# A change to a kernel

A Trainium2 kernel in raw Bass. Each change is traced through the code before it is run; then its result is given, and at the end why.

## The kernel

This version passes the check below. Parts that the changes do not touch are left out, as marked.

~~~python
from collections import namedtuple
from contextlib import ExitStack
import concourse.bass as bass
from concourse import mybir
ALU = mybir.AluOpType
ACT = mybir.ActivationFunctionType
AX = mybir.AxisListType
F32 = mybir.dt.float32
F16 = mybir.dt.float16
BF16 = mybir.dt.bfloat16
I32 = mybir.dt.int32
B, C, H, W = 2, 256, 64, 64
N = H * W
CT = C // 128
HEADS, D = 8, 32
G = 4
NG = HEADS // G
CH = 512
NC = N // CH
JT = N // 128
CM = C // 4
M = N // 4
MT = M // 128
LP = G * CH // 128
EPS = 1e-5
QS = 16.0
MW = 1024.0
MW1 = 256.0
SCORE1 = 1.0 / (QS * QS)
PS = 1024.0
WS = 256.0
# ... lines 32 to 48 stand in the diff
TERMS = [(0, 0), (0, 1), (1, 0)]
SIDES = [("g", c, k) for c in range(NC) for k in range(CT)] + [("gt", m, 0) for m in range(MT)]
SIDES.insert(16, ("turn", 0, 0))
TURNED = SIDES.index(("turn", 0, 0))
FIRST = 3
# ... lines 54 to 60 stand in the diff
    x_v = x.rearrange("b (t p) n -> b p t n", p=128)
    out_v = out.rearrange("b (t p) n -> b p t n", p=128)
    with ExitStack() as root:
        used = {}
        def unique(name):
            used[name] = used.get(name, 0) + 1
            return name if used[name] == 1 else f"{name}_{used[name]}"
        def sb(ctx, name, shape, dt=F32):
            return ctx.enter_context(nc.sbuf_tensor(unique(name), shape, dt))
        def sem(ctx, name):
            return ctx.enter_context(nc.semaphore(unique(name)))
        scores6 = root.enter_context(nc.psum_tensor("scores6", [128, 6 * CH], F32))
        bank = [scores6[:, i * 3 * CH:(i + 1) * 3 * CH] for i in range(2)]
        psOL = root.enter_context(nc.psum_tensor("psOL", [128, 2 * CH], F32))
        psO, psL = psOL[:, 0:CH], psOL[:, CH:2 * CH]
        def slot(i):
            return scores6[:, (i % 6) * CH:(i % 6 + 1) * CH]
        wq = [sb(root, f"wq_{n}", [128, CT, 3 * C], F16) for n in ("hi", "lo")]
        wp_sb = sb(root, "wp_sb", [128, CT, C])
        cw = [sb(root, f"cw_{n}", [128, CT, CM + CM + C], F16) for n in ("hi", "lo")]
# ... lines 81 to 83 left out
        ident = sb(root, "ident", [128, 128])
        ones = sb(root, "ones", [128, D])
        spread = sb(root, "spread", [64, 128])
        X = sb(root, "X", [128, CT, N])
        O = sb(root, "O", [128, CT, N])
        heads = sb(root, "heads", [128, 128], BF16)
        worst = sb(root, "worst", [1, B * NG + 1])
        safe = sb(root, "safe", [1, 1], I32)
        L = sb(root, "L", [128, CH])
        Ls = sb(root, "Ls", [128, NG, NC, LP])
        bound = sb(root, "bound", [128, 4])
        arena = sb(root, "arena", [128, 32 * KB])
        def view(at, shape, dt=F32):
            size = 4 if dt == F32 else 2
# ... lines 98 to 119 stand in the diff
        s_w = sem(root, "s_w")
        s_zero = sem(root, "s_zero")
        s_sp = sem(root, "s_sp")
        s_id = sem(root, "s_id")
        s_hd = sem(root, "s_hd")
# ... lines 125 to 139 left out
        def load_x(sp, b, c):
            cs = slice(c * CH, (c + 1) * CH)
            sp.dma_start(X[:, :, cs], x_v[b, :, :, cs]).then_inc(s_x[c], 16)
        def end_phase(sems):
            with nc.Block() as block:
                @block.gpsimd
                def _(pool):
                    for s in sems[0::5]:
                        pool.sem_clear(s)
                @block.vector
                def _(dve):
                    for s in sems[1::5]:
                        dve.sem_clear(s)
                @block.scalar
                def _(act):
# ... lines 155 to 164 left out
        def keep_busy(bank, times):
            for _ in range(times):
                nc.tensor.matmul(bank, wq[0][:, 0, 0:128], wq[0][:, 0, 0:CH], start=True, stop=True)
# ... lines 168 to 200 left out
        def scalar_setup(act):
            act.wait_ge(s_wq, 16)
            nc.scalar.activation(wq[0][:], wq32, ACT.Copy, scale=WS).then_inc(s_wqs, 1)
        def scalar_weights(act):
            act.wait_ge(s_w, LOADED)
            nc.scalar.activation(cw[0][:], cw32, ACT.Copy, scale=WS).then_inc(s_cw, 1)
# ... lines 207 to 209 left out
        def vector_weights(dve):
            dve.wait_ge(s_w, LOADED)
            nc.vector.tensor_scalar(sA[:, :, 0], col[:, :, 5], EPS, None, ALU.add).then_inc(s_bn, 1)
# ... lines 213 to 215 left out
            nc.vector.scalar_tensor_tensor(out=cw[1][:], in0=cw32, scalar=WS, in1=cw[0][:],
                                           op0=ALU.mult, op1=ALU.subtract).then_inc(s_cw, 1)
        def vector_deviation(dve):
            dve.wait_ge(s_sq0, 1)
            nc.vector.tensor_tensor(sA[:, :, 1], sA[:, :, 0], col[:, :, 2], ALU.mult).then_inc(s_bn, 1)
            nc.vector.tensor_tensor(col[:, :, 6], col[:, :, 1], col[:, :, 4], ALU.subtract).then_inc(s_bn, 1)
            dve.wait_ge(s_bn, 4)
            nc.vector.tensor_tensor(col[:, :, 7], col[:, :, 6], sA[:, :, 1], ALU.mult).then_inc(s_bn, 1)
            dve.wait_ge(s_bn, 5)
            nc.vector.tensor_tensor(sA[:, :, 2], col[:, :, 7], col[:, :, 3], ALU.add).then_inc(s_bn, 1)
            nc.vector.tensor_scalar(sA[:, :, 3], sA[:, :, 1], 1.0 / (PS * QS), None, ALU.mult).then_inc(s_bn, 1)
            dve.wait_ge(s_bn, 7)
        def projection(g):
            s_mm = sem(root, f"s_mm_{g}")
            s_ev = sem(root, f"s_ev_{g}")
            s_hi = sem(root, f"s_hi_{g}")
            s_xh = sem(root, f"s_xh_{g}")
            s_xl = sem(root, f"s_xl_{g}")
            s_sq = sem(root, f"s_sqr_{g}")
# ... lines 235 to 240 stand in the diff
                def unit(c, k):
                    w = 3 * c + k
                    if w >= 6:
                        pe.wait_ge(s_ev, c - 1)
                    outs = slice(k * C + g * 128, k * C + (g + 1) * 128)
                    for n, (wp, xp) in enumerate(((0, Xh), (1, Xh), (0, Xl))):
                        if n == 0:
                            pe.wait_ge(s_xh, c + 1)
                        if n == 2 and c == 0 and k == 0 and between:
                            between(pe)
                        if n == 2:
                            pe.wait_ge(s_xl, c + 1)
                        for t in range(CT):
                            last = nc.tensor.matmul(slot(w), wq[wp][:, t, outs], xp[:, t, c * CH:(c + 1) * CH],
                                                    start=(n == 0 and t == 0), stop=(n == 2 and t == CT - 1))
                    last.then_inc(s_mm, 1)
                def value_unit(c):
                    if c >= 2:
                        pe.wait_ge(s_ve, c - 1)
                    for r in range(4):
                        js = slice((4 * c + r) * 128, (4 * c + r + 1) * 128)
                        for t in range(CT):
                            for n, (xp, wp) in enumerate(((Xh, 0), (Xh, 1), (Xl, 0))):
                                last = nc.tensor.matmul(
# ... lines 265 to 267 left out
                    last.then_inc(s_vm, 1)
# ... lines 269 to 274 left out
            def scalar(act, loaded, room, q_free):
                def high(c):
                    cs = slice(c * CH, (c + 1) * CH)
                    if loaded:
                        act.wait_ge(s_x[c], loaded)
                    nc.scalar.activation(Xh[:, :, cs], X[:, :, cs], ACT.Copy, scale=QS).then_inc(s_xh, 1)
                if room:
# ... lines 282 to 298 stand in the diff
            def vector(dve, between):
                def largest(c):
                    dve.wait_ge(s_sq, c + 1)
                    if c >= 2:
                        dve.wait_ge(s_nx, c - 1)
                    nc.vector.tensor_tensor(most, most if c >= 2 else sq[0], sq[c % 2], ALU.max).then_inc(s_nx, 1)
                def low(c):
                    cs = slice(c * CH, (c + 1) * CH)
                    dve.wait_ge(s_xh, c + 1)
                    nc.vector.scalar_tensor_tensor(out=Xl[:, :, cs], in0=X[:, :, cs], scalar=QS, in1=Xh[:, :, cs],
                                                   op0=ALU.mult, op1=ALU.subtract).then_inc(s_xl, 1)
                low(0)
# ... lines 311 to 333 stand in the diff
            s_pv = sem(root, f"s_pv_{g}")
            s_add = sem(root, f"s_add_{g}")
            s_sum = sem(root, f"s_sum_{g}")
            s_o_free = sem(root, f"s_o_free_{g}")
            s_l_free = sem(root, f"s_l_free_{g}")
            s_out = sem(root, f"s_out_{g}")
            s_inv = sem(root, f"s_inv_{g}")
# ... lines 341 to 421 stand in the diff
                sums_of_acc(pe, NC - 1)
            def slot_free(act, m):
                c, j = divmod(m, JT)
                act.wait_ge(s_pv, m + 1)
                if j in SUM_D:
                    for k in range(2):
                        act.wait_ge(s_dma[k], 16 * (c * len(SUM_D) + SUM_D.index(j) + 1))
# ... lines 429 to 484 stand in the diff
            def vector_end(dve):
                sums_out(dve, NC - 1)
            def gpsimd(pool, clean):
                for c in range(NC):
                    if c == 2 and clean:
                        pool.wait_ge(s_out, 16)
# ... lines 491 to 500 stand in the diff
                                elif ahead:
                                    pool.wait_ge(ahead.signals["sum"], NC * 2 - 1)
                                nc.gpsimd.dma_start(dst, src).then_inc(s_dma[k], 16)
                            else:
                                pool.wait_ge(s_dma[k], 16 * (c * len(SUM_D) + i))
                                nc.gpsimd.dma_start(dst, src, accum_op=ALU.add).then_inc(s_dma[k], 16)
                for k in range(2):
                    pool.wait_ge(s_dma[k], 16 * NC * len(SUM_D))
                pool.dma_reset(range(s_dma[0].num, s_dma[1].num + 1))
            def sync(sp, b, following=None):
                for c in range(NC):
# ... lines 512 to 526 stand in the diff
            R1 = view(0, (1, 1, N))[:, 0, 0]
            Rr = R1[0:64, :]
            Yh = view(16 * KB, (1, CT, N), F16)[:, 0]
            Yl = view(32 * KB, (1, CT, N), F16)[:, 0]
# ... lines 531 to 549 stand in the diff
            PB = view(LATE + 18 * KB, (1, 1, M), F16)[:, 0, 0]
            GTh = view(LATE + 20 * KB, (1, MT, C), F16)[:, 0]
            GTl = view(LATE + 24 * KB, (1, MT, C), F16)[:, 0]
            z = view(LATE + 28 * KB, (1, 2, CH))[:, 0]
            res = view(LATE + 32 * KB, (1, 2, CH))[:, 0]
            Rb = [junk[:, k, :].rearrange("p (g n) -> p g n", n=CH) for k in range(2)] + [z, res]
# ... lines 556 to 562 left out
            s_mm = sem(root, "s_mm1")
            s_ev = sem(root, "s_ev1")
# ... lines 565 to 569 left out
            s_hi = sem(root, "s_hi1")
# ... lines 571 to 585 left out
            s_tr = sem(root, "s_tr")
# ... lines 587 to 597 left out
            ROWS = [0, 1, NC - 1, NC]
# ... lines 599 to 601 left out
            HALF = JT // 2
# ... lines 603 to 631 left out
            def tensor(pe, b, between):
# ... lines 633 to 643 left out
                def project(c, t):
# ... lines 645 to 648 left out
                    for k in range(CT):
                        last = nc.tensor.matmul(slot(u % 4), wp_sb[:, k, t * 128:(t + 1) * 128],
                                                O[:, k, c * CH:(c + 1) * CH], start=(k == 0), stop=(k == CT - 1))
                    last.then_inc(s_mm, 1)
                def theta_phi(c):
# ... lines 654 to 659 left out
                    for n, (w, y) in enumerate(terms):
                        last = nc.tensor.matmul(slot(4 + c % 2), w, y, start=(n == 0), stop=(n == len(terms) - 1))
                    last.then_inc(s_tp, 1)
                def side(s):
                    kind, x, k = SIDES[s]
# ... lines 665 to 668 left out
                    if kind == "g":
# ... lines 670 to 673 left out
                        for n, (w, y) in enumerate(terms):
                            last = nc.tensor.matmul(side_bank(s), w, y, start=(n == 0), stop=(n == len(terms) - 1))
                    elif kind == "gt":
                        pe.wait_ge(s_gp, CT * x + CT)
                        for t in range(CT):
                            last = nc.tensor.matmul(side_bank(s)[:, 0:C], Gp[:, t, x * 128:(x + 1) * 128],
                                                    ww_sb[:, t, :], start=(t == 0), stop=(t == CT - 1))
                    else:
                        pe.wait_ge(s_mb, HALF)
                        last = nc.tensor.transpose(side_bank(s)[0:HALF, 0:128], stat[:, 0, 0:HALF], ident[:, :])
                    last.then_inc(s_side, 1)
                if b == 0:
# ... lines 686 to 692 stand in the diff
                    between(pe)
                    keep_busy(slot(0), 4)
                for c in range(NC):
                    if c + 1 in BY_PE:
                        broadcast(c + 1)
                    for t in range(CT):
                        project(c, t)
# ... lines 700 to 709 left out
                for i in range(JT):
                    for s in SIDES_AT[i]:
                        side(s)
                    if i == 0:
                        pe.wait_ge(s_ev, CT * NC)
# ... lines 715 to 718 left out
                    if i == JT - 4:
                        pe.wait_ge(s_lo, NC)
                        pe.wait_ge(s_hi, 2 * NC)
# ... lines 722 to 724 left out
                    for k in range(M // CH):
                        ks = slice(k * CH, (k + 1) * CH)
                        nc.tensor.matmul(two_banks(i)[:, ks], TA[:, its], PA[:, ks], start=True, stop=False)
                        last = nc.tensor.matmul(two_banks(i)[:, ks], TB[:, its], PB[:, ks],
                                                start=False, stop=True)
                    last.then_inc(s_s0, 1)
                def scores(c, p, k):
                    o = NE * p + k
                    for r in range(SZ[k]):
                        m = slice((3 * k + r) * 128, (3 * k + r + 1) * 128)
                        dst = bank[o % 2][:, r * CH:(r + 1) * CH]
                        nc.tensor.matmul(dst, PA[:, m], TA[:, bass.ds(c * CH, CH)], start=True, stop=False)
                        last = nc.tensor.matmul(dst, PB[:, m], TB[:, bass.ds(c * CH, CH)],
                                                start=False, stop=True)
                    last.then_inc(s_s, 1)
# ... lines 740 to 1005 left out
            def sync(sp, b, dram, following):
                def rows(k):
                    cs = slice(ROWS[k] * CH, ROWS[k + 1] * CH)
                    for g in range(NG):
                        sp.dma_start(Rr[32 * g:32 * g + G, cs], r_dram[dram, g * G:(g + 1) * G, cs]).then_inc(s_rc[k], 16)
                if b is not None:
                    sp.wait_ge(behind.signals["l_free"], NC)
                for n in BUFFERS:
                    spread_rows(sp, dram, n)
                sp.wait_ge(s_rec, 1)
                for g in range(NG):
                    sp.dma_start(r_dram[dram, g * G:(g + 1) * G, N - CH:N], Ls[:, g, NC - 1, :]).then_inc(s_back, 16)
                sp.wait_ge(s_back, 16 * NG)
                rows(2)
                for n in range(len(BUFFERS), len(BY_DMA)):
                    sp.wait_ge(s_norm, BY_DMA[n - len(BUFFERS)] + 1)
                    spread_rows(sp, dram, n)
                sp.dma_start(ww_sb, ww.rearrange("(t p) o -> p t o", p=128)).then_inc(s_ww, 16)
                sp.wait_ge(s_ww, 16)
                sp.wait_ge(s_free, TURNED + 1)
                sp.dma_start(TB[CM:CM + 1, 0:N // 2], m16T[:, 0, :]).then_inc(s_row, 16)
                sp.wait_ge(s_t, 1)
                sp.dma_start(TB[CM:CM + 1, N // 2:N], m16T[:, 1, :]).then_inc(s_row, 16)
                sp.wait_ge(s_t, 2)
                sp.dma_start(r1_dram[dram, 0:1, :].rearrange("a (i n) -> (a i) n", n=128), sumT).then_inc(s_r1, 16)
                sp.wait_ge(s_r1, 16)
                sp.dma_start(R1, r1_dram[dram, 0:1, :].broadcast_to([128, N])).then_inc(s_r1, 16)
                sp.wait_ge(s_row, 32)
                for c in range(NC):
                    for t in range(CT):
                        sp.wait_ge(s_res, c * 2 + t + 1)
                        sp.dma_start(out_v[dram, :, t, c * CH:(c + 1) * CH], res[:, t, :]).then_inc(s_st, 16)
                    if following is not None:
                        load_x(sp, following, c)
                sp.wait_ge(s_st, 16 * (CT * NC + 1))
# ... lines 1041 to 1050 left out
        project = [projection(g) for g in range(NG)]
# ... lines 1052 to 1065 left out
        with nc.Block() as block:
# ... lines 1067 to 1100 left out
            def _(dve):
# ... lines 1102 to 1117 left out
                nc.vector.tensor_reduce(worst[:, B * NG:B * NG + 1], worst[:, 0:B * NG], AX.X, ALU.max).then_inc(s_bn, 1)
# ... lines 1119 to 1123 left out
            def _(pool):
# ... lines 1125 to 1128 left out
                    layer1.gpsimd(pool, b, clean_first if b + 1 < B else None)
            @block.sync
            def _(sp):
                sync_setup(sp)
                for b in range(B):
# ... lines 1134 to 1143 stand in the diff
        def general(b):
            with ExitStack():
                for g in range(NG):
                    with nc.Block() as block:
                        @block.tensor
                        def _(pe):
                            project[g].tensor(pe, None)
                        @block.scalar
                        def _(act):
                            project[g].scalar(act, 16 if g == 0 else None, None, None)
                        @block.vector
                        def _(dve):
                            project[g].vector(dve, None)
                        @block.sync
                        def _(sp):
# ... lines 1159 to 1164 stand in the diff
                        Kst = view(RING_AT + 8 * KB, (1, 1, N), F16)[:, 0, 0]
                        Pg = view(RING_AT + 16 * KB, (1, 2, CH))[:, 0]
                        rec = view(RING_AT + 20 * KB, (1, 1, CH))[:, 0, 0]
                        mp = view(RING_AT + 22 * KB, (1, JT, 2))[:, 0]
                        mcol = view(RING_AT + 23 * KB, (1, 1, JT))[:, 0, 0]
                        mrow = view(RING_AT + 23 * KB + 128, (1, 1, 128), F16)[0:JT, 0, 0]
                        one = view(RING_AT + 23 * KB + 512, (1, 1, JT))[:, 0, 0]
                        s_st = sem(c2, "s_gst")
# ... lines 1173 to 1179 left out
                        for h in range(G):
                            rows = slice(h * D, (h + 1) * D)
                            with nc.Block() as block:
                                @block.gpsimd
                                def _(pool):
                                    pool.sem_inc(s_m, 1)
                                @block.vector
                                def _(dve):
                                    nc.vector.memset(Qst[96:128, :], 0.0)
                                    nc.vector.memset(Kst[96:128, :], 0.0).then_inc(s_set, 1)
                                    dve.wait_ge(s_set, 1)
                                    nc.vector.memset(Kst[96:97, :], MW)
                                    nc.vector.memset(L[:], 1.0)
                                    nc.vector.memset(Ls[:, g, NC - 1, :], 1.0)
                                    nc.vector.memset(one, 1.0).then_inc(s_set, 1)
                                    with dve.Fori(0, JT) as it:
                                        for k in range(2):
                                            dve.wait_ge(s_s, it * 2 + k + 1)
                                            nc.vector.tensor_reduce(mp[:, bass.ds(it, 1), k], scores6[:, 0:4 * CH],
                                                                    AX.X, ALU.max).then_inc(s_m, 1)
                                    dve.wait_ge(s_m, 2 * JT + 1)
                                    nc.vector.tensor_reduce(mcol[:, :], mp, AX.X, ALU.max).then_inc(s_t, 1)
# ... lines 1202 to 1208 stand in the diff
                                            for c in range(4):
                                                last = nc.tensor.matmul(
                                                    scores6[:, c * CH:(c + 1) * CH], Qst[0:96, bass.ds(it * 128, 128)],
                                                    Kst[0:96, (4 * k + c) * CH:(4 * k + c + 1) * CH], start=True, stop=True)
                                            last.then_inc(s_s, 1)
                                    pe.wait_ge(s_t, 1)
                                    nc.tensor.transpose(psL[0:JT, 0:128], mcol[:, :], ident[:, :]).then_inc(s_t, 1)
                                @block.scalar
                                def _(act):
                                    act.wait_ge(s_t, 2)
# ... lines 1219 to 1233 stand in the diff
                                def _(pool):
                                    pool.sem_inc(s_t, 2)
                                    pool.sem_inc(s_p, 2)
                                @block.tensor
                                def _(pe):
                                    with pe.Fori(0, NC) as c:
                                        for j in range(JT):
                                            pe.wait_ge(s_p, c * JT + j + 1)
                                            nc.tensor.matmul(scores6[:, (j % 2) * CH:(j % 2 + 1) * CH],
                                                             Kst[:, j * 128:(j + 1) * 128],
                                                             Qst[:, bass.ds(c * CH, CH)], start=True, stop=True
# ... lines 1245 to 1253 left out
                                def _(act):
                                    with act.Fori(0, NC) as c:
                                        for j in range(JT):
                                            act.wait_ge(s_s, c * JT + j + 1)
                                            act.wait_ge(s_t, c * JT + j + 1)
                                            nc.scalar.activation(Pg[:, j % 2, :], scores6[:, (j % 2) * CH:(j % 2 + 1) * CH],
                                                                 ACT.Exp, scale=SCORE).then_inc(s_p, 1)
                                @block.vector
                                def _(dve):
                                    dve.sem_inc(s_o, 1)
                                    with dve.Fori(0, NC) as c:
                                        dve.wait_ge(s_t, (c + 1) * JT + 2)
                                        nc.vector.reciprocal(rec[rows, :], psL[rows, :]).then_inc(s_rec, 1)
# ... lines 1267 to 1301 left out
    def stacked(*names):
        return _np.stack([_np.asarray(inputs[f"L1_conv_{name}"]) for name in names], axis=1)
# ... lines 1304 to 1319 left out
~~~

## The check

Each version is built for the chip and then run in the instruction-level simulator with its race detector on. The run must end, and the outputs must be finite and agree with the reference within bounds. A version can fail by a data race, a semaphore race, a deadlock, NaN or inf, wrong values, a read of memory that it has not written, or a refusal by the build. The simulator fills memory that was never written with NaN and refuses most reads of bytes that still belong to an earlier tile.

## Change 1, to the kernel above

~~~diff
--- before.py
+++ after.py
@@ -32,17 +32,24 @@
 YS = 1.0 / (QS * WS)
 LIMIT = 60.0
 SCORE = 1.0 / (QS * QS * float(D) ** 0.5)
-RING = 8
-LAG = 2
+GROUP = 3
+RING = 24
 SUM_D = [2, 6, 9, 13, 16, 20, 23, 27]
 SUM_V = [j for j in range(JT) if j not in SUM_D]
 ADDS = len(SUM_V) - 1
-PV_FROM = 2
-PV_MORE = [8, 14, 20, 26]
+UNITS = NC * JT * G
+GROUPS = -(-UNITS // GROUP)
+def group_size(k):
+    return min(GROUP, UNITS - k * GROUP)
+def exps_through(c, j):
+    return ((c * JT + j) * G + G - 1) // GROUP + 1
 def adds_through(j):
     return max(1, sum(1 for t in SUM_V if t <= j) - 1)
-def halves_by(i):
-    return sum(3 if k in PV_MORE else 2 for k in range(PV_FROM, i + 1))
+def halves_by(k):
+    if k == GROUPS - 1:
+        return 2 * NC * JT
+    halves = min(k * GROUP // 2, 2 * (min((k + 1) * GROUP, UNITS) // G))
+    return halves - (halves % (2 * JT) in (1, 2 * JT - 1))
 BY_DMA = [3, 4, 5, 6]
 BY_PE = [c for c in range(NC) if c not in BY_DMA]
 BUFFERS = range(4)
@@ -54,7 +61,7 @@
 SIDES_AT = [[] for _ in range(JT)]
 for _s in range(FIRST, len(SIDES)):
     SIDES_AT[(_s - FIRST) * (JT - 1) // (len(SIDES) - FIRST)].append(_s)
-assert SUM_V[:2] == [0, 1] and halves_by(JT - 1) == 2 * JT and JT % RING == 0
+assert SUM_V[:2] == [0, 1] and RING % GROUP == 0 and RING % G == 0
 Part = namedtuple("Part", "tensor tensor_end scalar vector vector_end gpsimd sync sems signals")
 KB = 1024
 def conv_seq(nc, x, wqkv, wproj, gw, tw, pw, ww, vectors, biases, out, r_dram, r1_dram):
@@ -98,22 +105,25 @@
             flat = arena[:, at // 4:(at + size * shape[0] * shape[1] * shape[2]) // 4]
             flat = flat if dt == F32 else flat.bitcast(dt)
             return flat.rearrange("p (a b c) -> p a b c", b=shape[1], c=shape[2])
-        RING_AT = 48 * KB
+        SECOND_AT = 48 * KB
+        RING_AT = 56 * KB
         LATE = 82 * KB
-        Q = view(0, (1, 2, N), F16)[:, 0]
-        K = view(16 * KB, (1, 2, N), F16)[:, 0]
-        V = view(32 * KB, (1, JT, G * D))[:, 0]
-        QK = view(0, (2, 2, N), F16)
-        Xh = view(RING_AT, (1, CT, N), F16)[:, 0]
-        Xl = view(RING_AT + 16 * KB, (1, CT, N), F16)[:, 0]
-        sq = [view(80 * KB + 2 * KB * k, (1, 2, CH), BF16)[:, 0] for k in range(2)]
-        most = view(84 * KB, (1, 2, CH), BF16)[:, 0]
-        top = view(86 * KB, (1, 1, CH), BF16)[:, 0, 0]
-        P = view(RING_AT, (1, RING * G, CH))[:, 0]
-        acc = view(RING_AT + 64 * KB, (1, G, CH))[:, 0]
-        accD = view(RING_AT + 72 * KB, (1, G, CH))[:, 0]
-        wq32 = view(RING_AT + 40 * KB, (1, CT, 3 * C))[:, 0]
-        cw32 = view(RING_AT + 48 * KB, (1, CT, CM + CM + C))[:, 0]
+        SUMS_AT = RING_AT + 2 * KB * RING
+        KS = view(0, (1, G, N), F16)[:, 0]
+        QS2 = [view(32 * KB + 4 * KB * k, (1, G, CH), F16)[:, 0] for k in range(2)]
+        V = view(40 * KB, (1, JT, G * D))[:, 0]
+        Xl = view(RING_AT, (1, CT, N), F16)[:, 0]
+        sq = [view(RING_AT + 16 * KB + 2 * KB * k, (1, 2, CH), BF16)[:, 0] for k in range(2)]
+        most = view(RING_AT + 20 * KB, (1, 2, CH), BF16)[:, 0]
+        top = view(RING_AT + 22 * KB, (1, 1, CH), BF16)[:, 0, 0]
+        staged = [view(RING_AT + 24 * KB + 4 * KB * k, (2, 2, CH), F16) for k in range(2)]
+        Xh = view(RING_AT + 32 * KB, (1, CT, N), F16)[:, 0]
+        P = view(RING_AT, (1, RING, CH))[:, 0]
+        acc = [view(SUMS_AT + 8 * KB * k, (1, G, CH))[:, 0] for k in range(2)]
+        accD = view(SUMS_AT + 16 * KB, (1, G, CH))[:, 0]
+        wq32 = view(SUMS_AT, (1, CT, 3 * C))[:, 0]
+        cw32 = view(SUMS_AT + 8 * KB, (1, CT, CM + CM + C))[:, 0]
+        q_dram = nc.dram_tensor("q_parts", (2, 128, N), F16, kind="Internal").ap()
         tw_sb, pw_sb, gw_sb = cw32[:, 0, 0:CM], cw32[:, :, CM:2 * CM], cw32[:, :, 2 * CM:]
         s_wq = sem(root, "s_wq")
         s_wqs = sem(root, "s_wqs")
@@ -235,6 +245,9 @@
             s_nx = sem(root, f"s_nx_{g}")
             s_vm = sem(root, f"s_vm_{g}")
             s_ve = sem(root, f"s_ve_{g}")
+            s_st = [sem(root, f"s_stacked{k}_{g}") for k in range(2)]
+            def stacked(c):
+                return 16 * (1 + 6 * G + (1 + 3 * G) * (c // 2))
             def both_units(c):
                 return scores6[:, 3 * c % 6 * CH:(3 * c % 6 + 2) * CH].rearrange("p (k n) -> p k n", n=CH)
             def tensor(pe, between):
@@ -282,17 +295,19 @@
                     room(act)
                 high(0)
                 for c in range(NC):
-                    cs = slice(c * CH, (c + 1) * CH)
                     if c + 1 < NC:
                         high(c + 1)
                     act.wait_ge(s_mm, 2 * c + 2)
                     if c == 0 and q_free:
                         act.wait_ge(*q_free)
-                    nc.scalar.activation(QK[:, :, 0, cs], both_units(c), ACT.Copy, scale=1.0 / WS).then_inc(s_hi, 1)
+                    if c >= 2:
+                        act.wait_ge(s_st[c % 2], stacked(c - 2))
+                    nc.scalar.activation(staged[c % 2][:, :, 0, :], both_units(c), ACT.Copy, scale=1.0 / WS
+                                         ).then_inc(s_hi, 1)
                     if c >= 2:
                         act.wait_ge(s_nx, max(1, c - 2))
                     act.wait_ge(s_hi, c + 1)
-                    nc.scalar.activation(sq[c % 2], QK[:, :, 0, cs], ACT.Square).then_inc(s_sq, 1)
+                    nc.scalar.activation(sq[c % 2], staged[c % 2][:, :, 0, :], ACT.Square).then_inc(s_sq, 1)
                     act.wait_ge(s_vm, c + 1)
                     nc.scalar.activation(V[:, 4 * c:4 * c + 4, :].rearrange("p j n -> p (j n)"), slot(3 * c + 2),
                                          ACT.Copy, scale=1.0 / (QS * WS)).then_inc(s_ve, 1)
@@ -311,23 +326,37 @@
                 if between:
                     between(dve)
                 for c in range(NC):
-                    cs = slice(c * CH, (c + 1) * CH)
                     if c + 1 < NC:
                         low(c + 1)
                     dve.wait_ge(s_hi, c + 1)
-                    nc.vector.scalar_tensor_tensor(out=QK[:, :, 1, cs], in0=both_units(c), scalar=1.0 / WS,
-                                                   in1=QK[:, :, 0, cs], op0=ALU.mult, op1=ALU.subtract
+                    nc.vector.scalar_tensor_tensor(out=staged[c % 2][:, :, 1, :], in0=both_units(c), scalar=1.0 / WS,
+                                                   in1=staged[c % 2][:, :, 0, :], op0=ALU.mult, op1=ALU.subtract
                                                    ).then_inc(s_ev, 1)
                     if c >= 2:
                         largest(c - 1)
                 largest(NC - 1)
                 dve.wait_ge(s_nx, NC - 1)
                 nc.vector.tensor_tensor(top, most[:, 0, :], most[:, 1, :], ALU.max).then_inc(s_nx, 1)
-            sems = [s_mm, s_ev, s_hi, s_xh, s_xl, s_sq, s_nx, s_vm, s_ve]
-            signals = dict(ev=s_ev, ve=s_ve, nx=s_nx)
-            return Part(tensor, None, scalar, vector, None, None, None, sems, signals)
+            def sync(sp):
+                for c in range(NC):
+                    cs = slice(c * CH, (c + 1) * CH)
+                    sp.wait_ge(s_ev, c + 1)
+                    for h in range(G):
+                        heads_rows = slice(h * D, (h + 1) * D)
+                        for r, part in enumerate((0, 0, 1)):
+                            sp.dma_start(KS[r * D:(r + 1) * D, h, cs], staged[c % 2][heads_rows, 1, part, :]
+                                         ).then_inc(s_st[c % 2], 16)
+                        if c < 2:
+                            for r, part in enumerate((0, 1, 0)):
+                                sp.dma_start(QS2[c][r * D:(r + 1) * D, h, :], staged[c][heads_rows, 0, part, :]
+                                             ).then_inc(s_st[c], 16)
+                    sp.dma_start(q_dram[:, :, cs].rearrange("s p n -> p s n"), staged[c % 2][:, 0, :, :]
+                                 ).then_inc(s_st[c % 2], 16)
+            sems = [s_mm, s_ev, s_hi, s_xh, s_xl, s_sq, s_nx, s_vm, s_ve] + s_st
+            signals = dict(ev=s_ev, ve=s_ve, nx=s_nx, st=s_st, stacked=stacked)
+            return Part(tensor, None, scalar, vector, None, None, sync, sems, signals)
         def attention(g, ready_for, ahead):
-            s_ev, s_ve, s_nx = (ready_for.signals[n] for n in ("ev", "ve", "nx"))
+            s_ev, s_ve, s_nx, s_st, stacked = (ready_for.signals[n] for n in ("ev", "ve", "nx", "st", "stacked"))
             s_dma = [sem(root, f"s_dma{k}_{g}") for k in range(2)]
             s_ready = sem(root, f"s_ready_{g}")
             s_exp = sem(root, f"s_exp_{g}")
@@ -341,81 +370,86 @@
             s_r = sem(root, f"s_ri_{g}")
             s_b = sem(root, f"s_b_{g}")
             s_tr = sem(root, f"s_tr0_{g}")
-            lead, both = psO, psL
+            s_q = [sem(root, f"s_q{k}_{g}") for k in range(2)]
+            guard = psL
+            def both(c):
+                return (psO, psL)[c % 2]
             def sums_of_acc(pe, c):
                 pe.wait_ge(s_add, (c + 1) * ADDS)
                 for h in range(G):
-                    last = nc.tensor.matmul(both[h * D:(h + 1) * D, :], ones[:], acc[:, h, :], start=False, stop=True)
+                    last = nc.tensor.matmul(both(c)[h * D:(h + 1) * D, :], ones[:], acc[c % 2][:, h, :],
+                                            start=False, stop=True)
                 last.then_inc(s_sum, 1)
             def sums_of_dma(pe, c):
                 pe.wait_ge(s_o_free, c + 1)
                 for k in range(2):
                     pe.wait_ge(s_dma[k], 16 * len(SUM_D) * (c + 1))
                 for h in range(G):
-                    last = nc.tensor.matmul(both[h * D:(h + 1) * D, :], ones[:], accD[:, h, :], start=True, stop=False)
+                    last = nc.tensor.matmul(both(c)[h * D:(h + 1) * D, :], ones[:], accD[:, h, :],
+                                            start=True, stop=False)
                 last.then_inc(s_sum, 1)
             def tensor(pe, free):
-                def scores(c, j):
-                    cs = slice(c * CH, (c + 1) * CH)
-                    rest = bank[(c * JT + j) % 2]
-                    dst = [lead] + [rest[:, k * CH:(k + 1) * CH] for k in range(G - 1)]
-                    if c == 0 and j % 4 == 0:
-                        pe.wait_ge(s_ev, j // 4 + 1)
-                    for n, (kp, qp) in enumerate(TERMS):
-                        for h in range(G):
-                            rows = slice(h * D, (h + 1) * D)
-                            last = nc.tensor.matmul(dst[h], K[rows, kp, j * 128:(j + 1) * 128], Q[rows, qp, cs],
-                                                    start=(n == 0), stop=(n == 2))
+                def scores(k):
+                    for i in range(group_size(k)):
+                        n, h = divmod(k * GROUP + i, G)
+                        c, j = divmod(n, JT)
+                        if h == 0 and c == 0 and j % 4 == 0:
+                            pe.wait_ge(s_st[j // 4 % 2], stacked(j // 4))
+                        if h == 0 and j == 0 and c == 1:
+                            pe.wait_ge(s_st[1], stacked(1))
+                        if h == 0 and j == 0 and c >= 2:
+                            pe.wait_ge(s_q[c % 2], 48 * (c // 2))
+                        for m in range(4):
+                            last = nc.tensor.matmul(bank[k % 2][m * D:(m + 1) * D, i * CH:(i + 1) * CH],
+                                                    KS[0:3 * D, h, j * 128 + m * D:j * 128 + (m + 1) * D],
+                                                    QS2[c % 2][0:3 * D, h, :], start=True, stop=True)
                     last.then_inc(s_ready, 1)
-                def values(c, j, lo, hi):
-                    if j == 0 and lo == 0 and c:
-                        pe.wait_ge(s_l_free, c)
-                    if j == 0 and lo == 0 and c == 0:
+                def values(n, lo, hi):
+                    c, j = divmod(n, JT)
+                    if j == 0 and lo == 0 and c >= 2:
+                        pe.wait_ge(s_l_free, c - 1)
+                    if j == 0 and lo == 0 and c == 1:
                         pe.wait_ge(s_b, 3)
-                    r = (c * JT + j) % RING * G
+                    r = n * G % RING
                     for h in range(G):
-                        last = nc.tensor.matmul(both[h * D:(h + 1) * D, lo:hi], V[:, j, h * D:(h + 1) * D],
+                        last = nc.tensor.matmul(both(c)[h * D:(h + 1) * D, lo:hi], V[:, j, h * D:(h + 1) * D],
                                                 P[:, r + h, lo:hi], start=(j == 0), stop=(j == JT - 1))
                     if hi == CH:
                         last.then_inc(s_pv, 1)
                 if free:
                     pe.wait_ge(*free)
-                keep_busy(both, 7)
+                keep_busy(guard, 7)
                 pe.wait_ge(s_ev, NC - 1)
                 pe.wait_ge(s_ve, NC - 1)
-                scores(0, 0)
-                keep_busy(both, 3)
+                scores(0)
+                keep_busy(guard, 3)
                 pe.wait_ge(s_ev, NC)
                 pe.wait_ge(s_ve, NC)
-                for n in range(1, LAG):
-                    pe.wait_ge(s_exp, 2 * n - 1)
-                    scores(0, n)
-                for n in range(NC * JT):
-                    c, i = divmod(n, JT)
-                    if n + LAG < NC * JT:
-                        pe.wait_ge(s_exp, 2 * (n + LAG) - 1)
-                        scores(*divmod(n + LAG, JT))
-                    else:
-                        pe.wait_ge(s_exp, 2 * n + 2)
-                    if n == 0:
+                scores(1)
+                for k in range(GROUPS):
+                    pe.wait_ge(s_exp, k + 1)
+                    if k + 2 < GROUPS:
+                        scores(k + 2)
+                    if k == 0:
                         pe.wait_ge(s_nx, NC)
-                        nc.tensor.matmul(both, heads[:], top, start=True, stop=True).then_inc(s_tr, 1)
-                    if n == 1:
+                        nc.tensor.matmul(guard, heads[:], top, start=True, stop=True).then_inc(s_tr, 1)
+                    if k == 2:
                         pe.wait_ge(s_b, 2)
                         pe.wait_ge(s_id, 2)
-                        nc.tensor.transpose(both[0:1, 0:128], bound[:, 2:3], ident[:, :]).then_inc(s_tr, 1)
-                    if i == 0 and c:
-                        sums_of_dma(pe, c - 1)
-                    if i == 1 and c:
-                        sums_of_acc(pe, c - 1)
-                    at, end = halves_by(i - 1), halves_by(i)
+                        nc.tensor.transpose(guard[0:1, 0:128], bound[:, 2:3], ident[:, :]).then_inc(s_tr, 1)
+                    for c in range(NC - 1):
+                        if k == exps_through(c, JT - 1) + 2:
+                            sums_of_dma(pe, c)
+                        if k == exps_through(c, JT - 1) + 3:
+                            sums_of_acc(pe, c)
+                    at, end = halves_by(k - 1) if k else 0, halves_by(k)
                     while at < end:
-                        j, odd = divmod(at, 2)
+                        n, odd = divmod(at, 2)
                         if odd or at + 1 == end:
-                            values(c, j, odd * CH // 2, (odd + 1) * CH // 2)
+                            values(n, odd * CH // 2, (odd + 1) * CH // 2)
                             at += 1
                         else:
-                            values(c, j, 0, CH)
+                            values(n, 0, CH)
                             at += 2
             def tensor_end(pe):
                 sums_of_dma(pe, NC - 1)
@@ -429,56 +463,63 @@
                 else:
                     act.wait_ge(s_add, c * ADDS + adds_through(j))
             def room(act):
-                for m in range(NC * JT - RING, NC * JT - RING + 5):
+                for m in range(NC * JT - RING // G, NC * JT - RING // G + 2):
                     slot_free(act, m)
             def scalar(act):
-                for n in range(NC * JT):
-                    r = n % RING * G
-                    act.wait_ge(s_ready, n + 1)
-                    if n >= RING:
-                        slot_free(act, n - RING)
-                    nc.scalar.activation(P[:, r, :], lead, ACT.Exp, scale=SCORE).then_inc(s_exp, 1)
-                    nc.scalar.activation(P[:, r + 1:r + G, :], bank[n % 2].rearrange("p (u n) -> p u n", n=CH),
+                for k in range(GROUPS):
+                    u, size = k * GROUP, group_size(k)
+                    act.wait_ge(s_ready, k + 1)
+                    if u == 6:
+                        act.wait_ge(s_nx, NC)
+                    if u == 12:
+                        for c in (NC - 2, NC - 1):
+                            act.wait_ge(s_st[c % 2], stacked(c))
+                    for m in range(u, u + size):
+                        if m % G == 0 and m >= RING:
+                            slot_free(act, (m - RING) // G)
+                    nc.scalar.activation(P[:, u % RING:u % RING + size, :],
+                                         bank[k % 2][:, 0:size * CH].rearrange("p (u n) -> p u n", n=CH),
                                          ACT.Exp, scale=SCORE).then_inc(s_exp, 1)
             def output_out(dve, c):
                 dve.wait_ge(s_pv, (c + 1) * JT)
-                nc.vector.tensor_copy(O[:, g, c * CH:(c + 1) * CH], both).then_inc(s_o_free, 1)
+                nc.vector.tensor_copy(O[:, g, c * CH:(c + 1) * CH], both(c)).then_inc(s_o_free, 1)
             def sums_out(dve, c):
                 dve.wait_ge(s_sum, (c + 1) * 2)
                 if c:
                     dve.wait_ge(s_out, 16 * c)
                 elif ahead:
                     dve.wait_ge(ahead.signals["out"], 16 * NC)
-                nc.vector.tensor_copy(L[:], both).then_inc(s_l_free, 1)
+                nc.vector.tensor_copy(L[:], both(c)).then_inc(s_l_free, 1)
             def vector(dve, at, room):
                 dve.wait_ge(s_tr, 1)
-                nc.vector.tensor_reduce(bound[:, 0:1], both, AX.X, ALU.max).then_inc(s_b, 1)
+                nc.vector.tensor_reduce(bound[:, 0:1], guard, AX.X, ALU.max).then_inc(s_b, 1)
                 dve.wait_ge(s_b, 1)
                 nc.vector.tensor_tensor(bound[:, 2:3], bound[:, 0:1], bound[:, 0:1], ALU.mult).then_inc(s_b, 1)
                 dve.wait_ge(s_tr, 2)
-                nc.vector.tensor_reduce(worst[:, at:at + 1], both[0:1, 0:128], AX.X, ALU.max).then_inc(s_b, 1)
+                nc.vector.tensor_reduce(worst[:, at:at + 1], guard[0:1, 0:128], AX.X, ALU.max).then_inc(s_b, 1)
                 if room:
                     dve.wait_ge(*room)
                 for c in range(NC):
-                    if c:
-                        sums_out(dve, c - 1)
                     for n in range(ADDS):
+                        if n == 1 and c:
+                            sums_out(dve, c - 1)
                         j = SUM_V[n + 1]
-                        dve.wait_ge(s_exp, 2 * (c * JT + j) + 2)
-                        r = (c * JT + j) % RING * G
+                        dve.wait_ge(s_exp, exps_through(c, j))
+                        r = (c * JT + j) * G % RING
+                        new = acc[c % 2]
                         if n == 0:
-                            r0 = (c * JT + SUM_V[0]) % RING * G
+                            r0 = (c * JT + SUM_V[0]) * G % RING
                             old = P[:, r0:r0 + G, :]
                         else:
                             dve.wait_ge(s_add, c * ADDS + n)
-                            old = acc[:]
+                            old = new
                         if j == JT - 1:
-                            nc.vector.tensor_tensor(acc[:, 0:2, :], old[:, 0:2, :], P[:, r:r + 2, :], ALU.add)
+                            nc.vector.tensor_tensor(new[:, 0:2, :], old[:, 0:2, :], P[:, r:r + 2, :], ALU.add)
                             output_out(dve, c)
-                            nc.vector.tensor_tensor(acc[:, 2:G, :], old[:, 2:G, :], P[:, r + 2:r + G, :], ALU.add
+                            nc.vector.tensor_tensor(new[:, 2:G, :], old[:, 2:G, :], P[:, r + 2:r + G, :], ALU.add
                                                     ).then_inc(s_add, 1)
                         else:
-                            nc.vector.tensor_tensor(acc[:], old, P[:, r:r + G, :], ALU.add).then_inc(s_add, 1)
+                            nc.vector.tensor_tensor(new, old, P[:, r:r + G, :], ALU.add).then_inc(s_add, 1)
                         if n == ADDS // 2 and c:
                             dve.wait_ge(s_out, 16 * c)
                             nc.vector.reciprocal(Ls[:, g, c - 1:c, :], Ls[:, g, c - 1:c, :]).then_inc(s_inv, 1)
@@ -491,10 +532,10 @@
                         clean(pool)
                     for i, j in enumerate(SUM_D):
                         for k in range(2):
-                            r = (c * JT + j) % RING * G + 2 * k
+                            r = (c * JT + j) * G % RING + 2 * k
                             src = P[:, r:r + 2, :].rearrange("p h n -> p (h n)")
                             dst = accD[:, 2 * k:2 * k + 2, :].rearrange("p h n -> p (h n)")
-                            pool.wait_ge(s_exp, 2 * (c * JT + j) + 2)
+                            pool.wait_ge(s_exp, exps_through(c, j))
                             if i == 0:
                                 if c:
                                     pool.wait_ge(s_sum, c * 2 - 1)
@@ -512,15 +553,23 @@
                     if c == NC - 1:
                         sp.wait_ge(s_r, 16 * (NC - 1))
                     if c == NC - 1 and following:
-                        sp.wait_ge(s_ready, NC * JT)
+                        sp.wait_ge(s_ready, GROUPS)
                         following(sp)
                     sp.wait_ge(s_l_free, c + 1)
                     sp.dma_start(Ls[:, g, c:c + 1, :], L[0:128:D, :]).then_inc(s_out, 16)
+                    if c + 2 < NC:
+                        cs = slice((c + 2) * CH, (c + 3) * CH)
+                        sp.wait_ge(s_ready, exps_through(c, JT - 1))
+                        sp.wait_ge(s_st[c % 2], stacked(c + 2))
+                        for r, part in enumerate((0, 1, 0)):
+                            sp.dma_start(QS2[c % 2][r * D:(r + 1) * D, :, :],
+                                         q_dram[part, :, cs].rearrange("(h d) n -> d h n", d=D)
+                                         ).then_inc(s_q[c % 2], 16)
                     if c < NC - 1:
                         sp.wait_ge(s_inv, c + 1)
                         sp.dma_start(r_dram[b, g * G:(g + 1) * G, c * CH:(c + 1) * CH], Ls[:, g, c:c + 1, :]
                                      ).then_inc(s_r, 16)
-            sems = [s_ready, s_exp, s_pv, s_add, s_sum, s_o_free, s_l_free, s_out, s_inv, s_r, s_b, s_tr] + s_dma
+            sems = [s_ready, s_exp, s_pv, s_add, s_sum, s_o_free, s_l_free, s_out, s_inv, s_r, s_b, s_tr] + s_dma + s_q
             signals = dict(out=s_out, sum=s_sum, ready=s_ready, exp=s_exp, l_free=s_l_free, r=s_r, room=room)
             return Part(tensor, tensor_end, scalar, vector, vector_end, gpsimd, sync, sems, signals)
         def second_layer(behind, homes):
@@ -531,19 +580,19 @@
             Ph = view(16 * KB, (2, MT, CH), F16)
             Pl = view(32 * KB, (2, MT, CH), F16)
             P32 = O[:].rearrange("p t (m n) -> p t m n", n=CH)
-            junk = view(RING_AT, (1, 2, M))[:, 0]
-            th = view(RING_AT + 8 * KB, (1, 2, CH))[0:CM, 0]
-            ph = view(RING_AT + 12 * KB, (1, 1, M))[0:CM, 0, 0]
-            Gp = view(RING_AT + 16 * KB, (1, CT, M))[:, 0]
-            keys = view(RING_AT + 24 * KB, (1, 2, CH // 4))[0:CM, 0]
-            pooled = view(RING_AT + 25 * KB, (1, 2, CH // 4))[:, 0]
-            ww_sb = view(RING_AT + 26 * KB, (1, CT, C))[:, 0]
-            sumT = view(RING_AT + 28 * KB, (1, 1, 128))[0:JT, 0, 0]
-            m16T = view(RING_AT + 28 * KB + 512, (1, 2, 128), F16)[0:JT // 2, 0]
-            mx = view(RING_AT + 29 * KB, (1, 1, JT))[:, 0, 0]
-            l1 = view(RING_AT + 29 * KB + 128, (1, 1, JT))[:, 0, 0]
-            stat = view(RING_AT + 29 * KB + 256, (1, 2, JT))[:, 0]
-            m16 = view(RING_AT + 29 * KB + 512, (1, 1, JT), F16)[:, 0, 0]
+            junk = view(SECOND_AT, (1, 2, M))[:, 0]
+            th = view(SECOND_AT + 8 * KB, (1, 2, CH))[0:CM, 0]
+            ph = view(SECOND_AT + 12 * KB, (1, 1, M))[0:CM, 0, 0]
+            Gp = view(SECOND_AT + 16 * KB, (1, CT, M))[:, 0]
+            keys = view(SECOND_AT + 24 * KB, (1, 2, CH // 4))[0:CM, 0]
+            pooled = view(SECOND_AT + 25 * KB, (1, 2, CH // 4))[:, 0]
+            ww_sb = view(SECOND_AT + 26 * KB, (1, CT, C))[:, 0]
+            sumT = view(SECOND_AT + 28 * KB, (1, 1, 128))[0:JT, 0, 0]
+            m16T = view(SECOND_AT + 28 * KB + 512, (1, 2, 128), F16)[0:JT // 2, 0]
+            mx = view(SECOND_AT + 29 * KB, (1, 1, JT))[:, 0, 0]
+            l1 = view(SECOND_AT + 29 * KB + 128, (1, 1, JT))[:, 0, 0]
+            stat = view(SECOND_AT + 29 * KB + 256, (1, 2, JT))[:, 0]
+            m16 = view(SECOND_AT + 29 * KB + 512, (1, 1, JT), F16)[:, 0, 0]
             TA = view(LATE, (1, 1, N), F16)[:, 0, 0]
             TB = view(LATE + 8 * KB, (1, 1, N), F16)[:, 0, 0]
             PA = view(LATE + 16 * KB, (1, 1, M), F16)[:, 0, 0]
@@ -686,7 +735,7 @@
                     pe.wait_ge(s_sp, SPREAD)
                     pe.wait_ge(s_cw, 2)
                 if between:
-                    pe.wait_ge(behind.signals["exp"], 2 * NC * JT)
+                    pe.wait_ge(behind.signals["exp"], GROUPS)
                 broadcast(0)
                 if between:
                     keep_busy(slot(0), 6)
@@ -1134,10 +1183,12 @@
                     if b:
                         sp.wait_ge(s_clean, CLEAN * b - 1)
                         sp.sem_inc(s_past, 1)
+                    project[0].sync(sp)
                     attend[0].sync(sp, b)
                     if b:
                         sp.wait_ge(s_clean, CLEAN * b)
                         sp.sem_inc(s_past, 1)
+                    project[1].sync(sp)
                     attend[1].sync(sp, b, lambda sp: layer1.signals["rows"](sp, b))
                     layer1.sync(sp, b, b, b + 1 if b + 1 < B else None)
         end_phase(once + first_sems + layer1.sems)
@@ -1159,6 +1210,7 @@
                             if g == 0:
                                 for c in range(NC):
                                     load_x(sp, b, c)
+                            project[g].sync(sp)
                     end_phase(project[g].sems + s_x)
                     with ExitStack() as c2:
                         Qst = view(RING_AT, (1, 1, N), F16)[:, 0, 0]
@@ -1202,7 +1254,7 @@
                                 @block.tensor
                                 def _(pe):
                                     pe.wait_ge(s_set, 2)
-                                    pe.wait_ge(s_st, 16 * 7)
+                                    pe.wait_ge(s_st, 16 * 5)
                                     with pe.Fori(0, JT) as it:
                                         for k in range(2):
                                             pe.wait_ge(s_m, it * 2 + k + 1)
@@ -1219,15 +1271,15 @@
                                     nc.scalar.mul(mrow[:, :], psL[0:JT, 0:128], -1.0 / MW).then_inc(s_t, 1)
                                 @block.sync
                                 def _(sp):
-                                    for dst, parts in ((Qst, ((Q, 0), (Q, 1), (Q, 0))), (Kst, ((K, 0), (K, 0), (K, 1)))):
-                                        for r, (src, part) in enumerate(parts):
-                                            sp.dma_start(dst[r * D:(r + 1) * D, :], src[rows, part, :]).then_inc(s_st, 16)
+                                    for r, part in enumerate((0, 1, 0)):
+                                        sp.dma_start(Qst[r * D:(r + 1) * D, :], q_dram[part, rows, :]).then_inc(s_st, 16)
+                                    sp.dma_start(Kst[0:3 * D, :], KS[0:3 * D, h, :]).then_inc(s_st, 16)
                                     sp.wait_ge(s_set, 2)
                                     sp.dma_start(r_dram[b, g * G + h, :].rearrange("(p n) -> p n", p=128), one
                                                  ).then_inc(s_st, 16)
                                     sp.wait_ge(s_t, 3)
                                     sp.dma_start(Qst[96:97, :], mrow[:, :]).then_inc(s_st, 16)
-                                    sp.wait_ge(s_st, 16 * 8)
+                                    sp.wait_ge(s_st, 16 * 6)
                             end_phase([s_st, s_set, s_s, s_m, s_t])
                             with nc.Block() as block:
                                 @block.gpsimd
~~~

### Trace

1. The hunks in order.
- Constants: `GROUP=3`, `RING=24` units, `UNITS=1024`, `GROUPS=342`, new `exps_through` and `halves_by`.
- Arena: `KS`, `QS2`, `V`, `staged`, `Xh`, `Xl`, `P`, `acc[2]`, `accD`, `wq32`, `cw32`, plus `q_dram`.
- Projection: `s_st` pair, `staged` replaces `QK`, new `sync` with stacking DMAs.
- Attention: `s_q`, `guard=psL`, `both(c)` alternating psO/psL, grouped scores, values, exps, adds, accumulating DMAs.
- Attention `sync`: `QS2` reloads.
- Second layer moves to `SECOND_AT`; its wait becomes `GROUPS`.
- SP program: calls `project[g].sync`.
- General path: `Qst`, `Kst` filled from `q_dram` and `KS`.

2. Arena bytes. KS 0-32 KB, QS2 32-40, V 32*128*4 = 16 KB at 40-56, P 24*2 KB at 56-104, acc 104-112 and 112-120, accD 120-128. The arena is 32*1024 fp32 = 128 KB, an exact fit. Inside the ring: Xl slots 0-7, sq 8-9, most 10, top 11, staged 12-15, Xh 16-23. wq32 (6 KB) and cw32 (3 KB) lie under acc[0] and acc[1].

3. Counts. `exps_through(0,31)` = 127//3+1 = 43. `halves_by`: k=0 gives 0, k=1 gives min(1,2)=1 then 0 by the correction, k=2 gives min(3,4)=3, k=340 gives min(510,510), k=341 gives 512. Could a split j=0 clear `has_written` for its other half? The Trainium skill's PSUM page says a `first_mm` matmul clears the whole bank in its quadrants. Remainders 1 and 63 are removed, so tiles 0 and 31 of every chunk go whole; the heads use separate quadrants. Closed.

4. Score banks. `scores(k+2)` writes `bank[k%2]` after `s_exp >= k+1`, so the read by group k has ended. The last group has size 1 and slices one bank. Each matmul has 96 rows, 32 columns and output at partition 0, 32, 64 or 96, which is a legal column tile. KS rows are Khi,Khi,Klo against Qhi,Qlo,Qhi: the three needed products. Values agree.

5. Can the ring overwrite projection data? Group u=6 covers unit 8 (sq) and waits `s_nx` NC; seven `largest` calls plus `top` give 8. Unit 11 overwrites `top` in group 3; its `s_ready` comes from scores(3), issued after the guard matmul at k=0, and the Trainium skill's TensorE page says matmuls complete in program order. Group u=12 waits both `stacked(6)` and `stacked(7)`. Xh at unit 16 follows. All closed by printed waits.

6. Stack counts. First chunk per parity: 12+12+1 = 25 DMAs, later 13; `stacked(c)` = 16*(25+13*(c//2)) agrees. Can chunk 2 help meet 400 on `s_st[0]`? Its DMAs wait `s_ev` 3, which needs the staged write, which waits `stacked(0)`. No mixing.

7. QS2 reloads. Chunk c+2 loads after `s_ready >= exps_through(c,31)` and `stacked(c+2)`; three DMAs give 48, and PE waits `48*(c//2)`: 48 for c=2, 144 for c=6. Is there a cycle? The load for chunk 2 follows `s_l_free` 1, from sums at PE step 46, while chunk-2 scores start with group 85 at PE step 83. No cycle.

8. Output banks. Chunk c starts in `both(c)`; c>=2 waits `s_l_free` c-1, the read of chunk c-2. c=1 waits `s_b` 3, the last guard read. `sums_of_dma(0)` at k=45 waits `s_o_free` 1; `halves_by(44)` = 66 covers 64, so the tile output exists. acc[c%2] is rewritten only after `sums_out(c-2)` in chunk c-1. accD's first copy waits `s_sum` 2c-1. Could the DVE, stuck at n=1, block the exps PE needs at step 46? Those reach unit 140, slot owner tile 29 of the previous chunk, whose adds are done. Closed.

9. Slot reuse. ACT group k needs pv of about tile (3k-22)/4, reached at PE step k-6, which, of the exps, needs only exp k-5. Tile 31's delayed add waits pv, which PE reaches at step 43 or 44, before that slot is wanted. No deadlock.

10. Projection 1 against attention 0. `room` waits tiles 250 and 251, units 1000-1007, slots 16-23: exactly Xh. Xl is written by DVE after `output_out` waited all pv. Staged overlays tile 255; the ACT write waits `s_mm` 2, behind PE's pv and behind `low(0)` on DVE. KS and QS2 rewrites wait `s_ev`, behind PE's last scores. q_dram rewrites are likewise behind `s_q`.

11. Second layer. Row loads into 0-16 KB follow `s_ready` GROUPS, when KS is free; junk over V and z, res over acc follow `l_free` NC. Next batch: Xh now overlies TA to GTh, yet ACT has finished its last layer exps, which follow the TA/PA score reads, and the piece at 102 KB needs `s_mm` 10 from PE. KS is written after `s_ev`. Lines 1052-1100, with the `free` and `q_free` arguments, are left out.

12. General path. `project[g].sync(sp)` ends its block with the DMAs of chunks 6 and 7 not waited for by any printed line; ACT waits only through chunk 5. Then `end_phase` clears `s_st`, and the later DMA reads `KS`. Is it executed? It is named as the fallback behind `safe` and `LIMIT`; the branch and the inputs are not printed. If taken, it can race on `s_st` and `KS`; a dynamic detector sees only executed instructions. The counts there, 3+1+1 = 5 and then 6, agree.

13. Weighing. The main path closes everywhere that lines are printed. The riskiest new access there is the exp over `staged`, closed by `act.wait_ge(s_st[c % 2], stacked(c))`. The remaining fault is conditional: a semaphore or data race in the fallback if the check enters it. The forecast is a pass, with that reservation.

Verdict before the run: it passes the check (chance of passing: 73 in 100).

### Result

The version passed the check.

## Why change 1 passed

A near version failed with a data race:

~~~text
RaceCondition: Single-core race (core 0)
WRITE(arena) without proper synchronization with prior op READ(arena) that updates s_stacked0_0 to 1024, but this WRITE only waited on s_stacked0_0 >= 816. The prior op is SDMA packets on HWDGE queue of SP (qSPDynamicHW) engines 0,1,2,3,4,5,6,7,8,9,10,11,12,13,14,15 (#138 on engine 0).
Prior Instruction I-39857 :  SP DMACopy out=[dt.float16@q_parts_set+3072:[[4096, 128], [524288, 2], [1, 512]]] in=[dt.float16@arena_set+36864:[[65536, 128], [512, 2], [1, 512]]] queue=qSPDynamicHW mode=Copy oob_is_err=True cce_op=AluOpType.bypass single_packet=False ant_dge_precooked=True  update:S[s_stacked0_0]+=16
[cut]
~~~

From that version to this one:

~~~diff
--- before.py
+++ after.py
@@ -49,5 +49,6 @@
     if k == GROUPS - 1:
         return 2 * NC * JT
-    return min(k * GROUP // 2, 2 * (min((k + 1) * GROUP, UNITS) // G))
+    halves = min(k * GROUP // 2, 2 * (min((k + 1) * GROUP, UNITS) // G))
+    return halves - (halves % (2 * JT) in (1, 2 * JT - 1))
 BY_DMA = [3, 4, 5, 6]
 BY_PE = [c for c in range(NC) if c not in BY_DMA]
@@ -113,8 +114,8 @@
         V = view(40 * KB, (1, JT, G * D))[:, 0]
         Xl = view(RING_AT, (1, CT, N), F16)[:, 0]
-        staged = [view(RING_AT + 16 * KB + 4 * KB * k, (2, 2, CH), F16) for k in range(2)]
-        sq = [view(RING_AT + 24 * KB + 2 * KB * k, (1, 2, CH), BF16)[:, 0] for k in range(2)]
-        most = view(RING_AT + 28 * KB, (1, 2, CH), BF16)[:, 0]
-        top = view(RING_AT + 30 * KB, (1, 1, CH), BF16)[:, 0, 0]
+        sq = [view(RING_AT + 16 * KB + 2 * KB * k, (1, 2, CH), BF16)[:, 0] for k in range(2)]
+        most = view(RING_AT + 20 * KB, (1, 2, CH), BF16)[:, 0]
+        top = view(RING_AT + 22 * KB, (1, 1, CH), BF16)[:, 0, 0]
+        staged = [view(RING_AT + 24 * KB + 4 * KB * k, (2, 2, CH), F16) for k in range(2)]
         Xh = view(RING_AT + 32 * KB, (1, CT, N), F16)[:, 0]
         P = view(RING_AT, (1, RING, CH))[:, 0]
@@ -469,4 +470,9 @@
                     u, size = k * GROUP, group_size(k)
                     act.wait_ge(s_ready, k + 1)
+                    if u == 6:
+                        act.wait_ge(s_nx, NC)
+                    if u == 12:
+                        for c in (NC - 2, NC - 1):
+                            act.wait_ge(s_st[c % 2], stacked(c))
                     for m in range(u, u + size):
                         if m % G == 0 and m >= RING:
~~~

The easiest place to break is the first lap of the ring. `P` shares bytes with `sq`, `most` and `top`, as it did before the change, and now with `staged`, and the projection's DMAs can still read `staged` while the first exps run.

In the near version `staged` began at `RING_AT + 16 * KB`, slot 8, and the exps had no wait for its readers. The message's source offset, 36864 fp16 elements, is 73728 bytes, or 72 KB: `staged[0]` there. The prior op brings `s_stacked0_0` to 1024 = `stacked(6)`, the `q_dram` copy of chunk 6. The write had waited only 816 = `stacked(4)`, the last wait ACT makes on that semaphore in the projection. The writer is cut from the message; likely it is the exp at `u == 6`, slots 6 to 8.

Here `staged` starts at slot 12, and at `u == 12` ACT runs `act.wait_ge(s_st[c % 2], stacked(c))` for chunks 6 and 7. At `u == 6`, `act.wait_ge(s_nx, NC)` covers slots 8 to 10. The deciding rule comes from the message: a write needs proper synchronization with the DMA that reads those bytes, and a wait for less than that DMA's full count does not give it. The Trainium skill's DMA page agrees that only a full count shows completion.

On a chip. No chip run of this version is shown, and a pass in the simulator leaves that open.

The trace in hindsight. The forecast was right. Step 5 decided it: it names both ACT waits and the slots they guard, and the near run shows what the second prevents. The recounts hold: `stacked(0)` 400, `stacked(6)` 1024, `exps_through(0,31)` 43, `halves_by(44)` 66, tiles 250 and 251 on slots 16 to 23. Steps 10 and 11 rest partly on left-out lines that order the engine programs; the pass settles them for the path that was run. Step 12's doubt stands in the passing version: in `general` no printed line waits for the DMAs of chunks 6 and 7 before `end_phase(project[g].sems + s_x)`. Whether the check enters `general`, or the end of a block waits for DMAs, is not printed. That path counts as not run.

To carry over. When a ring is laid over staging buffers that DMAs read, find the first ring write to each of those bytes and check that its engine has waited for the last reader's full semaphore count, not for the count of an earlier chunk.
